# Second set of gathered-row slots for the expert ring, with the gather, transpose and output-gather schedules re-indexed by pair and parity

A Trainium2 kernel in raw Bass, reviewed for correctness before it was run.

## The reference

~~~python
import numpy as np
import jax
import jax.numpy as jnp
def _softmax(x, axis=-1):
    return jax.nn.softmax(x, axis=axis)
def _gelu(x):
    return jax.nn.gelu(x, approximate=True)
def _silu(x):
    return jax.nn.silu(x)
def _sigmoid(x):
    return jax.nn.sigmoid(x)
def _layernorm(x, axis=-1, eps=1e-05):
    m = jnp.mean(x, axis=axis, keepdims=True)
    v = jnp.var(x, axis=axis, keepdims=True)
    return (x - m) / jnp.sqrt(v + eps)
def _scatter_add(tgt, idx, src, axis=0):
    return tgt.at[idx].add(src)
def _segment_sum(src, seg, n):
    return jax.ops.segment_sum(src, seg, n)
kernel_name = 'mk_adaln_d1_jaxref_r8_0be8da'
def setup_inputs(seed: int=0):
    np.random.seed(seed)
    _w = jnp.asarray
    def _L0_attn_setup():
        import jax, jax.numpy as jnp
        import numpy as np
        D = 128
        DR = 128
        FFN = 512
        K = 4
        B, T = (2, 512)
        CHUNK = 64
        EPS = 1e-06
        def rmsnorm(x, w):
            return x * jax.lax.rsqrt(jnp.mean(x * x, axis=-1, keepdims=True) + EPS) * w
        def lin(x, w):
            return jnp.einsum('btd,od->bto', x, w)
        def causal_conv(h, w, b):
            hc = jnp.transpose(h, (0, 2, 1))
            out = jax.lax.conv_general_dilated(hc, w, window_strides=(1,), padding=[(K - 1, 0)], dimension_numbers=('NCH', 'OIH', 'NCH'), feature_group_count=D)
            return jnp.transpose(out, (0, 2, 1)) + b
        def chunked_scan(a, v):
            b, s, d = a.shape
            pad = -s % CHUNK
            af = jnp.pad(a, ((0, 0), (0, pad), (0, 0)), constant_values=1.0)
            vf = jnp.pad(v, ((0, 0), (0, pad), (0, 0)))
            n = (s + pad) // CHUNK
            dc = af.reshape(b, n, CHUNK, d)
            vc = vf.reshape(b, n, CHUNK, d)
            cum_decay = jnp.exp(jnp.cumsum(jnp.log(jnp.clip(dc, 1e-10)), axis=2))
            intra = cum_decay * jnp.cumsum(vc / jnp.clip(cum_decay, 1e-10), axis=2)
            def step(state, xs):
                cd, it = xs
                cs = it + cd * state[:, None, :]
                return (cs[:, -1], cs)
            _, states = jax.lax.scan(step, jnp.zeros((b, d), jnp.float32), (jnp.transpose(cum_decay, (1, 0, 2, 3)), jnp.transpose(intra, (1, 0, 2, 3))))
            return jnp.transpose(states, (1, 0, 2, 3)).reshape(b, n * CHUNK, d)[:, :s]
        key = jax.random.key(seed)
        ks = jax.random.split(key, 8)
        s = lambda k, shape, scale: jax.random.normal(k, shape, jnp.float32) * scale
        db = np.zeros((DR,), np.float32)
        q = DR // 4
        db[:q] = -2.2
        db[q:3 * q] = 0.0
        db[3 * q:] = 4.6
        return {'x': s(ks[0], (B, T, D), 1.0), 'pre_norm_w': jnp.ones((D,), jnp.float32), 'conv_w': s(ks[1], (D, 1, K), 0.3), 'conv_b': jnp.zeros((D,), jnp.float32), 'w_a': s(ks[2], (DR, D), 0.02), 'w_i': s(ks[3], (DR, D), 0.02), 'w_v': s(ks[4], (DR, D), 0.02), 'out_proj_w': s(ks[5], (D, DR), 0.02), 'decay_bias': jnp.asarray(db), 'ffn_norm_w': jnp.ones((D,), jnp.float32), 'w_gate_up': s(ks[6], (2 * FFN, D), 0.02), 'w_down': s(ks[7], (D, FFN), 0.02)}
    _L0_attn_in = _L0_attn_setup()
    def _L0_ffn_setup():
        import jax, jax.numpy as jnp
        import numpy as np
        B, S, H, F, E, K = (4, 512, 128, 512, 8, 2)
        LN_EPS = 1e-05
        key = jax.random.key(seed)
        kx, kr, k1, k2 = jax.random.split(key, 4)
        x = jax.random.normal(kx, (B, S, H), dtype=jnp.float32)
        gamma = jnp.ones((H,), jnp.float32)
        beta = jnp.zeros((H,), jnp.float32)
        Wr = jax.random.normal(kr, (H, E), jnp.float32) * 0.02
        br = jnp.zeros((E,), jnp.float32)
        W1 = jax.random.normal(k1, (E, H, F), jnp.float32) * (1.0 / np.sqrt(H))
        b1 = jnp.zeros((E, F), jnp.float32)
        W2 = jax.random.normal(k2, (E, F, H), jnp.float32) * (1.0 / np.sqrt(F))
        b2 = jnp.zeros((E, H), jnp.float32)
        return {'x': x, 'gamma': gamma, 'beta': beta, 'Wr': Wr, 'br': br, 'W1': W1, 'b1': b1, 'W2': W2, 'b2': b2}
    _L0_ffn_in = _L0_ffn_setup()
    _L0_c = _w((lambda *s: np.random.randn(*s).astype(np.float32) * 0.05)(8, 128))
    _L0_wmod = _w((lambda *s: np.random.randn(*s).astype(np.float32) * 0.05)(128, 6 * 128) * 128 ** (-0.5))
    _d = {'L0_attn_x': _L0_attn_in['x'], 'L0_attn_pre_norm_w': _L0_attn_in['pre_norm_w'], 'L0_attn_conv_w': _L0_attn_in['conv_w'], 'L0_attn_conv_b': _L0_attn_in['conv_b'], 'L0_attn_w_a': _L0_attn_in['w_a'], 'L0_attn_w_i': _L0_attn_in['w_i'], 'L0_attn_w_v': _L0_attn_in['w_v'], 'L0_attn_out_proj_w': _L0_attn_in['out_proj_w'], 'L0_attn_decay_bias': _L0_attn_in['decay_bias'], 'L0_attn_ffn_norm_w': _L0_attn_in['ffn_norm_w'], 'L0_attn_w_gate_up': _L0_attn_in['w_gate_up'], 'L0_attn_w_down': _L0_attn_in['w_down'], 'L0_ffn_gamma': _L0_ffn_in['gamma'], 'L0_ffn_beta': _L0_ffn_in['beta'], 'L0_ffn_Wr': _L0_ffn_in['Wr'], 'L0_ffn_br': _L0_ffn_in['br'], 'L0_ffn_W1': _L0_ffn_in['W1'], 'L0_ffn_b1': _L0_ffn_in['b1'], 'L0_ffn_W2': _L0_ffn_in['W2'], 'L0_ffn_b2': _L0_ffn_in['b2'], 'L0_c': _L0_c, 'L0_wmod': _L0_wmod}
    _x0 = _d['L0_attn_x']
    _d['L0_attn_x'] = jax.random.normal(jax.random.fold_in(jax.random.key(seed), 1), (8, 512, 128), dtype=_x0.dtype)
    del _x0
    return _d
def reference(L0_attn_x, L0_attn_pre_norm_w, L0_attn_conv_w, L0_attn_conv_b, L0_attn_w_a, L0_attn_w_i, L0_attn_w_v, L0_attn_out_proj_w, L0_attn_decay_bias, L0_attn_ffn_norm_w, L0_attn_w_gate_up, L0_attn_w_down, L0_ffn_gamma, L0_ffn_beta, L0_ffn_Wr, L0_ffn_br, L0_ffn_W1, L0_ffn_b1, L0_ffn_W2, L0_ffn_b2, L0_c, L0_wmod):
    def _L0_attn_ref(x, pre_norm_w, conv_w, conv_b, w_a, w_i, w_v, out_proj_w, decay_bias, ffn_norm_w, w_gate_up, w_down):
        import jax, jax.numpy as jnp
        import numpy as np
        D = 128
        DR = 128
        FFN = 512
        K = 4
        B, T = (2, 512)
        CHUNK = 64
        EPS = 1e-06
        def rmsnorm(x, w):
            return x * jax.lax.rsqrt(jnp.mean(x * x, axis=-1, keepdims=True) + EPS) * w
        def lin(x, w):
            return jnp.einsum('btd,od->bto', x, w)
        def causal_conv(h, w, b):
            hc = jnp.transpose(h, (0, 2, 1))
            out = jax.lax.conv_general_dilated(hc, w, window_strides=(1,), padding=[(K - 1, 0)], dimension_numbers=('NCH', 'OIH', 'NCH'), feature_group_count=D)
            return jnp.transpose(out, (0, 2, 1)) + b
        def chunked_scan(a, v):
            b, s, d = a.shape
            pad = -s % CHUNK
            af = jnp.pad(a, ((0, 0), (0, pad), (0, 0)), constant_values=1.0)
            vf = jnp.pad(v, ((0, 0), (0, pad), (0, 0)))
            n = (s + pad) // CHUNK
            dc = af.reshape(b, n, CHUNK, d)
            vc = vf.reshape(b, n, CHUNK, d)
            cum_decay = jnp.exp(jnp.cumsum(jnp.log(jnp.clip(dc, 1e-10)), axis=2))
            intra = cum_decay * jnp.cumsum(vc / jnp.clip(cum_decay, 1e-10), axis=2)
            def step(state, xs):
                cd, it = xs
                cs = it + cd * state[:, None, :]
                return (cs[:, -1], cs)
            _, states = jax.lax.scan(step, jnp.zeros((b, d), jnp.float32), (jnp.transpose(cum_decay, (1, 0, 2, 3)), jnp.transpose(intra, (1, 0, 2, 3))))
            return jnp.transpose(states, (1, 0, 2, 3)).reshape(b, n * CHUNK, d)[:, :s]
        h = rmsnorm(x, pre_norm_w)
        h = causal_conv(h, conv_w, conv_b)
        a = jax.nn.sigmoid(lin(h, w_a) + decay_bias)
        i_gate = jax.nn.sigmoid(lin(h, w_i))
        v = lin(h, w_v)
        input_signal = jnp.sqrt(jnp.clip(1.0 - a * a, 1e-08)) * (i_gate * v)
        rec_out = chunked_scan(a, input_signal).astype(x.dtype)
        x = x + lin(rec_out, out_proj_w)
        hn = rmsnorm(x, ffn_norm_w)
        gu = lin(hn, w_gate_up)
        gate, up = (gu[..., :FFN], gu[..., FFN:])
        x = x + lin(jax.nn.silu(gate) * up, w_down)
        return x
    def _L0_ffn_ref(x, gamma, beta, Wr, br, W1, b1, W2, b2):
        import jax, jax.numpy as jnp
        import numpy as np
        B, S, H, F, E, K = (4, 512, 128, 512, 8, 2)
        LN_EPS = 1e-05
        residual = x
        mu = jnp.mean(x, axis=-1, keepdims=True)
        var = jnp.var(x, axis=-1, keepdims=True)
        xn = (x - mu) * jax.lax.rsqrt(var + LN_EPS) * gamma + beta
        probs = jax.nn.softmax(xn @ Wr + br, axis=-1)
        scores, idx = jax.lax.top_k(probs, K)
        def expert_fn(w):
            W1_e, b1_e, W2_e, b2_e = w
            return jax.nn.relu(xn @ W1_e + b1_e) @ W2_e + b2_e
        full = jax.lax.map(expert_fn, (W1, b1, W2, b2))
        full = jnp.moveaxis(full, 0, 2)
        c = jnp.einsum('ef,efh->eh', jax.nn.relu(b1), W2) + b2
        c_total = c.sum(axis=0)
        sel_full = jnp.take_along_axis(full, idx[..., None], axis=2)
        c_sel = c[idx]
        output = jnp.sum(scores[..., None] * (sel_full - c_sel + c_total), axis=2)
        return residual + output
    x = L0_attn_x
    mod = (_silu(L0_c) @ L0_wmod).reshape(L0_c.shape[0], 6, 1, -1)
    sa, ca, ga, sb, cb, gb = (mod[:, 0], mod[:, 1], mod[:, 2], mod[:, 3], mod[:, 4], mod[:, 5])
    ga = (2 * (ga >= 0) - 1) * jnp.maximum(jnp.abs(ga), 0.25)
    gb = (2 * (gb >= 0) - 1) * jnp.maximum(jnp.abs(gb), 0.25)
    h = _layernorm(x, axis=-1) * (1 + ca) + sa
    x = x + ga * _L0_attn_ref(h, L0_attn_pre_norm_w, L0_attn_conv_w, L0_attn_conv_b, L0_attn_w_a, L0_attn_w_i, L0_attn_w_v, L0_attn_out_proj_w, L0_attn_decay_bias, L0_attn_ffn_norm_w, L0_attn_w_gate_up, L0_attn_w_down)
    h = _layernorm(x, axis=-1) * (1 + cb) + sb
    x = x + gb * _L0_ffn_ref(h, L0_ffn_gamma, L0_ffn_beta, L0_ffn_Wr, L0_ffn_br, L0_ffn_W1, L0_ffn_b1, L0_ffn_W2, L0_ffn_b2)
    return x
_drawn_inputs = setup_inputs
def setup_inputs(seed=0):
    import zlib
    import numpy as np
    out = dict(_drawn_inputs(seed))
    spreads = {'L0_attn_pre_norm_w': (1.0, 0.6),
     'L0_attn_conv_b': (0.0, 0.8),
     'L0_attn_ffn_norm_w': (1.0, 0.6),
     'L0_ffn_gamma': (1.0, 0.6),
     'L0_ffn_beta': (0.0, 2.0),
     'L0_ffn_br': (0.0, 0.8),
     'L0_ffn_b1': (0.0, 2.0),
     'L0_ffn_b2': (0.0, 1.467)}
    factors = {'L0_attn_conv_w': 8.0,
     'L0_attn_w_a': 8.0,
     'L0_attn_w_i': 8.0,
     'L0_attn_w_v': 8.0,
     'L0_attn_out_proj_w': 8.0,
     'L0_attn_decay_bias': 8.0,
     'L0_attn_w_gate_up': 8.0,
     'L0_attn_w_down': 8.0,
     'L0_ffn_Wr': 4.693,
     'L0_ffn_W1': 4.382}
    for name, (base, spread) in spreads.items():
        noise = np.random.default_rng([zlib.crc32(name.encode()), seed]).standard_normal(out[name].shape)
        drawn = base * np.exp(spread * noise) if base else spread * noise
        out[name] = jnp.asarray(drawn.astype(out[name].dtype))
    for name, factor in factors.items():
        out[name] = (out[name] * factor).astype(out[name].dtype)
    return out
~~~

## The kernel before

This version passed the check below.

Parts that the change does not touch are left out, as marked.

~~~python
import math
from contextlib import ExitStack
import concourse.bass as bass
from concourse import mybir
F32 = mybir.dt.float32
BF16 = mybir.dt.bfloat16
U32 = mybir.dt.uint32
I32 = mybir.dt.int32
ALU = mybir.AluOpType
ACT = mybir.ActivationFunctionType
AX_X = mybir.AxisListType.X
P = 128
CHUNK = 64
TAPS = 4
TOP = 2
WAYS = 2
RING = 8
Y_RING = 4
W1_RING, LAG = 4, 3
LN_EPS = 1e-5
RMS_EPS = 1e-6
A_MIN = 1e-10
LOG_A_MIN = math.log(A_MIN)
OM_MIN = 1e-8
GATE_MIN = 0.25
SA, CA, GA, SB, CB, GB = range(6)
RES, TMP, SCR, CONV, AA, II, OM, LL, CD, EE = range(10)
F_RES, F_TMP, F_SILU, F_XN, F_IN, F_ACT = 0, 1, 2, 4, 5, 6
F_XNT = F_ACT + 3
LN_AT = (0, 2, 2)
def layer_kernel(nc, x, cT, wmod, conv_w, conv_b, pre_w, w_aT, w_iT, w_vT, out_wT, decay_b, ffn_w, w_guT, w_dT,
                 gamma, beta, w_r, b_r, w1, b1_by_feature, w2, b2, ident, scan_mask, iota, partition_id, out):
    B, T, D = x.shape
    E, _, F = w1.shape
    NT = T // P
    TT = B * NT
    G = B // WAYS
    FC = F // P
    GC = w_guT.shape[1] // P // 2
    NC = T // CHUNK
    HALVES = 2
    HT, HB = TT // HALVES, B // HALVES
    HS = -(-((TOP * HT * P + E * (P - 1)) // P) // RING) * RING
    ST = HALVES * HS
    HQ, QN = HS // RING, ST // RING
    assert QN - HQ - 1 == HB
    mods_dram = nc.dram_tensor("mods_scratch", [B, 6 * D], F32, kind="Internal").ap()
    shift_dram = nc.dram_tensor("shift_scratch", [1, E * D], F32, kind="Internal").ap()
    xn_dram = [nc.dram_tensor(f"xn_scratch{h}", [HT * P, D], F32, kind="Internal").ap() for h in range(HALVES)]
    y_dram = [nc.dram_tensor(f"y_scratch{h}", [HS * P, D], F32, kind="Internal").ap() for h in range(HALVES)]
    with ExitStack() as ctx:
        def sb(name, shape, dt=F32):
            return ctx.enter_context(nc.sbuf_tensor(name, shape, dt))
        def sem(name):
            return ctx.enter_context(nc.semaphore(name))
        def sems(name, n):
            return [sem(f"{name}{i}") for i in range(n)]
        banks = [ctx.enter_context(nc.psum_tensor(f"bank{i}", [P, 512], F32)) for i in range(8)]
        xs = sb("xs", [P, B, NT, D])
# ... lines 60 to 68 left out
        br_row = sb("br_row", [P, E])
        ident_sb = sb("ident_sb", [P, P])
        mask_sb = sb("mask_sb", [P, T])
        iota_sb = sb("iota_sb", [P, P])
# ... lines 73 to 77 left out
        b1_cols = sb("b1_cols", [P, E, FC])
        work = [sb(f"mixer{p}", [P, 10, T]) for p in range(WAYS)] + [sb(f"ffn{p}", [P, 10, T]) for p in range(WAYS)]
        mix_buf, ffn_buf = work[:WAYS], work[WAYS:]
        padded = [sb(f"padded{p}", [P, TAPS - 1 + T]) for p in range(WAYS)]
        h_next = [sb(f"h_next{p}", [P, T]) for p in range(WAYS)]
# ... lines 83 to 93 left out
        best = sb("best", [P, TT, 8])
        best_at = sb("best_at", [P, TT, 8], U32)
        at_f = sb("at_f", [P, TOP, TT])
        count_bf = sb("count_bf", [P, TT, E], BF16)
        b2_small = sb("b2_small", [1, E * D])
        before = sb("before", [P, P], BF16)
        ones_bf = sb("ones_bf", [P, P], BF16)
        tile_mask = sb("tile_mask", [P, E, HT])
        tile_sum, tile_end = sb("tile_sum", [P, E, HT]), sb("tile_end", [P, E, HT])
        cap_i, cap_r = sb("cap_i", [P, HALVES, E], I32), sb("cap_r", [P, HALVES, E], I32)
        cap_f, cap_end, cap_start = (sb(n, [P, HALVES, E]) for n in ("cap_f", "cap_end", "cap_start"))
        pos_f, pos = sb("pos_f", [P, TOP, TT]), sb("pos", [P, TOP, TT], U32)
        low_u, high_u = sb("low_u", [P, TOP, TT], U32), sb("high_u", [P, TOP, TT], U32)
        low_f, high_f = sb("low_f", [P, TOP, TT]), sb("high_f", [P, TOP, TT])
        tile_no = sb("tile_no", [P, HT], BF16)
        zeros_bf = sb("zeros_bf", [P, 2 * HS], BF16)
        token_f, token_of = sb("token_f", [P, ST]), sb("token_of", [P, ST], U32)
        expert_of = sb("expert_of", [1, ST], U32)
        x_at = sb("x_at", [P, 2, RING // 2], U32)
        y_at = sb("y_at", [P, 2, TOP * NT], U32)
        def flat(w, a, n, rows=P):
            return work[w][0:rows, a:a + -(-n // T), :].rearrange("p a t -> p (a t)")[:, 0:n]
        wmod_sb = flat(3, CD, 6 * D)
        mods_small = flat(0, CD, 6 * D, B)
        gate_sign = flat(1, CD, D, B)
        csum = flat(1, 0, E * D, 1)
        ctot = flat(1, 4, D, 1)
        b1_relu = flat(1, 6, E * FC)
        rank = work[1][:, 4, T // 2:T // 2 + HT * E].rearrange("p (t e) -> p t e", t=HT)
        tile_cmp = work[1][0:1, 6, 64:64 + HS * E].rearrange("p (s e) -> p s e", e=E)
        tile_start, expert_f, expert_c = (work[1][0:1, 7, i * HS:(i + 1) * HS] for i in range(3))
        chosen, picked = (work[0][:, 9, i * TOP * HT * E:(i + 1) * TOP * HT * E].rearrange(
            "p (k t e) -> p k t e", k=TOP, t=HT) for i in range(2))
        hot_slot = flat(0, 0, TOP * HT * P // 2).bitcast(BF16).rearrange("p (k t s) -> p k t s", k=TOP, t=HT)
        token_part = flat(0, 4, TOP * HT * HS).bitcast(BF16).rearrange("p (k t a s) -> p k t a s", k=TOP, t=HT, a=2)
        hot_tile = flat(0, 7, TOP * HT * HS // 2).bitcast(BF16).rearrange("p (k t s) -> p k t s", k=TOP, t=HT)
        x_slots = [work[1][:, 8 + r // 4, (r % 4) * D:(r % 4 + 1) * D] for r in range(RING)]
        xT_sb = [work[1][:, 5, r * P:(r + 1) * P] for r in range(2)]
        w1_now = [h[:] for h in h_next] + [work[1][:, 2 + r, :] for r in range(2)]
        hT_sb = [h[:] for h in turned]
        y_sb = [work[3][:, 8, r * D:(r + 1) * D] for r in range(Y_RING)]
        y_got = [[work[2][:, 2 + 2 * h + k, :] for k in range(TOP)] for h in range(2)]
        mixed = [work[3][:, 4 + h, :] for h in range(2)]
        x_loaded, mods_loaded, xn_free = sems("x_loaded", WAYS), sems("mods_loaded", WAYS), sems("xn_free", WAYS)
        cond_loaded, small_loaded, mixer_w_loaded = sem("cond_loaded"), sem("small_loaded"), sem("mixer_w_loaded")
        ffn_w_loaded, expert_w_loaded, rows_loaded = sem("ffn_w_loaded"), sem("expert_w_loaded"), sem("rows_loaded")
        b2_loaded = sem("b2_loaded")
        consts_set, taps_ready, pads_zero = sem("consts_set"), sem("taps_ready"), sem("pads_zero")
        cond_act, mods_mm, mods_step, mods_stored = sem("cond_act"), sem("mods_mm"), sem("mods_step"), sem("mods_stored")
        ln_stats, ln_mv, ln_var, ln_rstd = (sems(n, 3) for n in ("ln_stats", "ln_mv", "ln_var", "ln_rstd"))
        xhat = sems("xhat", 3)
        h_ready = sem("h_ready")
        rms_sum, rms_var, rms_rstd = (sems(n, 2) for n in ("rms_sum", "rms_var", "rms_rstd"))
        hr_ready, hrT_mm, hrT_copied = sem("hr_ready"), sem("hrT_mm"), sem("hrT_copied")
        conv_step = sem("conv_step")
# ... lines 149 to 152 left out
        log_decay, log_clip, inv_decay, decay = (sem(n) for n in ("log_decay", "log_clip", "inv_decay", "decay"))
        u_ready, w_ready, csum_ready = sem("u_ready"), sem("w_ready"), sem("csum_ready")
        ends_ready, state_ready, with_state, rec_ready = (
            sem(n) for n in ("ends_ready", "state_ready", "with_state", "rec_ready"))
        proj_mm, x2_ready = sem("proj_mm"), sem("x2_ready")
        hn_ready, hnT_mm, hnT_copied = sem("hn_ready"), sem("hnT_mm"), sem("hnT_copied")
        gate_mm, up_mm, silu_ready, act_ready = sem("gate_mm"), sem("up_mm"), sem("silu_ready"), sem("act_ready")
        down_mm, ffn_gated, x1_ready = sem("down_mm"), sem("ffn_gated"), sem("x1_ready")
        x2_gated, xg_ready, res_kept = sem("x2_gated"), sem("xg_ready"), sem("res_kept")
        h2_ready, h2_free, base_ready, xn_ready = (sem(n) for n in ("h2_ready", "h2_free", "base_ready", "xn_ready"))
        xnT_mm, xnT_copied, router_mm = sem("xnT_mm"), sem("xnT_copied"), sem("router_mm")
        logits_ready, shifted, exp_ready = sem("logits_ready"), sem("shifted"), sem("exp_ready")
        b1_relu_ready, shift_mm, shift_ready, shift_stored, shift_loaded = (
            sem(n) for n in ("b1_relu_ready", "shift_mm", "shift_ready", "shift_stored", "shift_loaded"))
        dve_step, counts_ready, ranks_mm, pos_ready, experts_ready = (
            sem(n) for n in ("dve_step", "counts_ready", "ranks_mm", "pos_ready", "experts_ready"))
        hot_ready, table_full, tokens_ready = sem("hot_ready"), sem("table_full"), sem("tokens_ready")
        x_at_ready = sem("x_at_ready")
        x_gathered, y_stored = sems("x_gathered", RING), sems("y_stored", Y_RING)
        xT_mm, xT_copied, w1_placed, hT_mm, hT_ready, y_mm, y_ready = (
            sem(n) for n in ("xT_mm", "xT_copied", "w1_placed", "hT_mm", "hT_ready", "y_mm", "y_ready"))
        pos_at_ready, y_gathered, out_stored = (sems(n, 2) for n in ("pos_at_ready", "y_gathered", "out_stored"))
        mix_first, mix_both, mix_gated, out_ready = (
            sems(n, 2) for n in ("mix_first", "mix_both", "mix_gated", "out_ready"))
        block = ctx.enter_context(nc.Block())
        DOWN_BANK = (0, 4)
        hr_buf = [buf[:, TMP] for buf in mix_buf]
        def ways(g):
            return () if g is None else range(WAYS)
        def seq(g, p):
            return g * WAYS + p + 1
        def in_rounds(eng, round_of, beside_last=()):
            round_of(0, None, None)
            round_of(1, 0, None)
            with eng.Fori(2, G) as g:
                round_of(g, g - 1, g - 2)
            round_of(None, G - 1, G - 2)
            round_of(None, None, G - 1, beside_last)
        def x_of(g, p):
            return xs[:, bass.ds(g * WAYS + p, 1)].rearrange("p b n d -> p (b n) d")
        def at_place(beside, place):
            if place < len(beside) and beside[place]:
                beside[place]()
        def wait_apart(eng, settled, count, s, value):
# ... lines 197 to 199 left out
            eng.wait_ge(s, value)
        def after_first(s, n):
            return not isinstance(s, int) or s >= n
        def tiles(ap):
            return ap.rearrange("p (n d) -> p n d", d=D)
        def each_tile(row, n=NT):
            return row.unsqueeze(1).to_broadcast([P, n, row.shape[-1]])
        @block.sync
        def _(sp):
            sp.dma_start(cT_sb[:], cT).then_inc(cond_loaded, 16)
            sp.dma_start(wmod_sb, wmod).then_inc(cond_loaded, 16)
            for p in range(WAYS):
                sp.dma_start(xs[:, p], x[p].rearrange("(n p) d -> p n d", p=P)).then_inc(x_loaded[p], 16)
            for dst, src in ((ident_sb[:], ident), (conv_sb[:], conv_w), (convb_sb[:], conv_b), (prew_sb[:], pre_w),
                             (decay_sb[:], decay_b), (ffnw_sb[:], ffn_w), (mask_sb[:], scan_mask.to_broadcast([P, T]))):
                sp.dma_start(dst, src).then_inc(small_loaded, 16)
# ... lines 216 to 239 left out
            for h in range(HALVES):
                with sp.Fori(h * G // 2, (h + 1) * G // 2) as g:
                    for p in range(WAYS):
                        sp.wait_ge(xn_ready, seq(g, p))
                        sp.dma_start(xn_dram[h][bass.ds((g * WAYS + p - h * HB) * T, T)].rearrange(
                            "(n p) d -> p n d", p=P), tiles(ffn_buf[p][:, F_XN])).then_inc(xn_free[p], 16)
            sp.wait_ge(shift_ready, 1)
            sp.dma_start(shift_dram, csum).then_inc(shift_stored, 16)
            sp.wait_ge(shift_stored, 16)
            sp.dma_start(shift_rows[:].rearrange("p e d -> p (e d)"),
                         shift_dram.to_broadcast([P, E * D])).then_inc(shift_loaded, 16)
            def store_y(half, q):
                for r in range(RING):
                    sp.wait_ge(y_ready, q * RING + r + 1)
                    sp.dma_start(y_dram[half][bass.ds((q * RING + r - half * HS) * P, P)],
                                 y_sb[r % Y_RING]).then_inc(y_stored[r % Y_RING], 16)
            def store_out(i, h):
                b = i * 2 + h
                sp.wait_ge(out_ready[h], i + 1)
                sp.dma_start(out[bass.ds(b, 1)].rearrange("b t d -> (b t) d").rearrange("(n p) d -> p n d", p=P),
                             tiles(mixed[h])).then_inc(out_stored[h], 16)
            with sp.Fori(0, HQ) as q:
                store_y(0, q)
            store_y(1, HQ)
            with sp.Fori(0, HB // 2) as i:
                for h in range(2):
                    store_y(1, HQ + 1 + i * 2 + h)
                    store_out(i, h)
            with sp.Fori(HB // 2, B // 2) as i:
                for h in range(2):
                    store_out(i, h)
# ... lines 271 to 273 left out
        def _(pe):
# ... lines 275 to 282 left out
            def turn(src, bank, done):
                for n in range(NT):
                    mm = pe.transpose(banks[bank][:, n * P:(n + 1) * P], src[:, n * P:(n + 1) * P], ident_sb[:])
                mm.then_inc(done, 1)
            def gate_up(g, chunks):
# ... lines 288 to 307 left out
            def turn_group(g, srcs, ready, done, copied):
                for p in ways(g):
# ... lines 310 to 312 left out
                    turn(srcs[p], 0, done)
            def round_of(n, a, b, beside=()):
                if b is not None:
                    pe.wait_ge(rows_loaded, 16 * 7)
# ... lines 317 to 362 left out
            def ranks(h):
                pe.wait_ge(counts_ready, h + 1)
                pe.wait_ge(*((tokens_ready, h) if h else (x2_ready, B)))
                counts = count_bf[:, h * HT:(h + 1) * HT].rearrange("p t e -> p (t e)")
                pe.matmul(banks[3 - h][:, 0:HT * E], before[:], counts, start=True, stop=True)
                pe.matmul(banks[3 - h][:, HT * E:2 * HT * E], ones_bf[:], counts,
                          start=True, stop=True).then_inc(ranks_mm, 1)
            def table(h):
                to = banks[2 + h][:, 0:2 * HS]
                pe.wait_ge(hot_ready, h + 1)
                pe.matmul(to, ones_bf[:], zeros_bf[:], start=True, stop=False)
                for k in range(TOP):
                    for t in range(HT):
                        pe.matmul(to, hot_slot[:, k, t], token_part[:, k, t].rearrange("p a s -> p (a s)"),
                                  start=False, stop=False)
                pe.matmul(to, ones_bf[:], zeros_bf[:], start=False, stop=True).then_inc(table_full, 1)
            def shift_products():
                pe.wait_ge(b1_relu_ready, 1)
                pe.wait_ge(expert_w_loaded, 32)
                for e in range(E):
                    half, at = divmod(e * D, 512)
                    for c in range(FC):
                        mm = pe.matmul(banks[5 + half][0:1, at:at + D], b1_relu[:, e * FC + c:e * FC + c + 1],
                                       w2_sb[:, e, c], start=(c == 0), stop=(c == FC - 1))
                mm.then_inc(shift_mm, 1)
            def first_table():
                table(0)
                shift_products()
            in_rounds(pe, round_of, (lambda: ranks(0), first_table))
            pe.wait_ge(experts_ready, 1)
            pe.wait_ge(shift_ready, 1)
            def turn_x(q, r):
                s = q * RING + r
                pe.wait_ge(x_gathered[r], q * 16 + 16)
                if after_first(s, 2):
                    pe.wait_ge(xT_copied, s - 1)
                pe.transpose(banks[4 + r % 2][:, 0:P], x_slots[r], ident_sb[:]).then_inc(xT_mm, 1)
            def expert(s):
                return pe.value_load(expert_of[0:1, bass.ds(s, 1)], min_val=0, max_val=E - 1)
            def first(q, r):
                s = q * RING + r
                pe.wait_ge(xT_copied, s + 1)
                pe.wait_ge(w1_placed, s + 1)
                if after_first(s, 2):
                    pe.wait_ge(hT_ready, s - 1)
                for c in range(FC):
                    mm = pe.matmul(banks[r % 2][:, c * P:(c + 1) * P], w1_now[r % W1_RING][:, c * P:(c + 1) * P],
                                   xT_sb[r % 2], start=True, stop=True)
                mm.then_inc(hT_mm, 1)
            def second(q, r):
                s = q * RING + r
                e = expert(s)
                pe.wait_ge(hT_ready, s + 1)
                if after_first(s, 2):
                    pe.wait_ge(y_ready, s - 1)
                for c in range(FC):
                    mm = pe.matmul(banks[6 + r % 2][:, 0:D], hT_sb[r % 2][:, c * P:(c + 1) * P],
                                   w2_sb[:, bass.ds(e, 1), c].rearrange("p e d -> p (e d)"),
                                   start=(c == 0), stop=(c == FC - 1))
                mm.then_inc(y_mm, 1)
            stages = (turn_x, first, second)
            for s in range(2 * RING):
                for lag, stage in enumerate(stages):
                    if s >= lag:
                        stage(*divmod(s - lag, RING))
                if s == 3:
                    ranks(1)
            table(1)
            pe.wait_ge(experts_ready, 2)
            with pe.Fori(2, QN) as q:
                for r in range(RING):
                    for lag, stage in enumerate(stages):
                        stage(q if r >= lag else q - 1, (r - lag) % RING)
            for s in range(ST, ST + 2):
                for lag, stage in enumerate(stages):
                    if s - lag < ST:
                        stage(*divmod(s - lag, RING))
        @block.scalar
        def _(act):
            act.wait_ge(cond_loaded, 32)
            nc.scalar.activation(cT_sb[:], cT_sb[:], ACT.Silu).then_inc(cond_act, 1)
            for h in range(2):
                act.wait_ge(mods_mm, h + 1)
                nc.scalar.copy(mods_small[:, h * 3 * D:(h + 1) * 3 * D], banks[h][0:B, 0:3 * D]).then_inc(mods_step, 1)
            act.wait_ge(small_loaded, 16 * 7)
            def mean_square(g, k, src, ready):
                for p in ways(g):
                    act.wait_ge(ready, seq(g, p))
                    for n in range(NT):
                        ins = nc.scalar.activation(tiles(mix_buf[p][:, (TMP, EE)[k]])[:, n], tiles(src[p])[:, n], ACT.Square,
                                                   scale=D ** -0.5, accum_out=sumsq[k * WAYS + p][:, n:n + 1])
                    ins.then_inc(rms_sum[k], 1)
            def over_rms(g, k, src, done):
                for p in ways(g):
                    act.wait_ge(rms_rstd[k], seq(g, p))
# ... lines 458 to 471 left out
            h0, x2 = [h[:] for h in h_next], [buf[:, F_IN] for buf in ffn_buf]
            def round_of(n, a, b, beside=()):
                at_place(beside, 0)
                silu(b, range(2, GC))
# ... lines 476 to 522 left out
                if b is not None:
                    act.wait_ge(router_mm, seq(b, WAYS - 1))
                    nc.scalar.copy(probs[:, bass.ds(b * (WAYS * NT), WAYS * NT)].rearrange("p n e -> p (n e)"),
                                   banks[1][:, 0:WAYS * NT * E]).then_inc(logits_ready, 1)
            def softmax_exp(h):
# ... lines 528 to 532 left out
            def relu_b1():
                act.wait_ge(rows_loaded, 16 * 7)
                act.wait_ge(xg_ready, B)
                nc.scalar.activation(b1_relu, b1_cols[:].rearrange("p e c -> p (e c)"),
                                     ACT.Relu).then_inc(b1_relu_ready, 1)
            in_rounds(act, round_of, (first_softmax, relu_b1))
            softmax_exp(1)
            def copy_x(q, r):
                act.wait_ge(xT_mm, q * RING + r + 1)
                nc.scalar.copy(xT_sb[r % 2], banks[4 + r % 2][:, 0:P]).then_inc(xT_copied, 1)
            def relu_h(q, r):
                s = q * RING + r
                e = act.value_load(expert_of[0:1, bass.ds(s, 1)], min_val=0, max_val=E - 1)
                act.wait_ge(hT_mm, s + 1)
                for c in range(FC):
                    at = slice(c * P, (c + 1) * P)
                    ins = nc.scalar.activation(hT_sb[r % 2][:, at], banks[r % 2][:, at], ACT.Relu,
                                               bias=b1_cols[:, bass.ds(e, 1), c])
                ins.then_inc(hT_ready, 1)
            act.wait_ge(experts_ready, 1)
            for s in range(2 * RING):
                copy_x(*divmod(s, RING))
                if s >= 1:
                    relu_h(*divmod(s - 1, RING))
            act.wait_ge(experts_ready, 2)
            with act.Fori(2, QN) as q:
                for r in range(RING):
                    copy_x(q, r)
                    relu_h(q if r >= 1 else q - 1, (r - 1) % RING)
            relu_h(QN - 1, RING - 1)
        @block.vector
        def _(dve):
# ... lines 565 to 653 left out
            def xn(p):
                return ffn_buf[p][:, F_XN]
            def round_of(n, a, b, beside=()):
                gated(b, range(2))
                at_place(beside, 0)
# ... lines 659 to 881 left out
            def expert(s):
                return dve.value_load(expert_of[0:1, bass.ds(s, 1)], min_val=0, max_val=E - 1)
            def place_w1(q, r):
                s = q * RING + r
                e = expert(s)
                if after_first(s, W1_RING):
                    dve.wait_ge(hT_mm, s + 1 - W1_RING)
                nc.vector.tensor_copy(w1_now[r % W1_RING],
                                      w1_sb[:, bass.ds(e, 1)].rearrange("p e f -> p (e f)")).then_inc(w1_placed, 1)
                return e
            def add_shift(q, r, e):
                s = q * RING + r
                dve.wait_ge(y_mm, s + 1)
                if not after_first(s, 1):
                    dve.wait_ge(shift_loaded, 16)
                    dve.wait_ge(base_ready, B)
                    for p in range(WAYS):
                        dve.wait_ge(xn_free[p], 16 * (G + 1))
                if after_first(s, Y_RING):
                    dve.wait_ge(y_stored[r % Y_RING], (q * (RING // Y_RING) + r // Y_RING) * 16)
                nc.vector.tensor_tensor(y_sb[r % Y_RING], banks[6 + r % 2][:, 0:D],
                                        shift_rows[:, bass.ds(e, 1)].rearrange("p e d -> p (e d)"),
                                        ALU.add).then_inc(y_ready, 1)
            def weigh_first(i, h):
                b = i * 2 + h
                dve.wait_ge(y_gathered[h], (i + 1) * (TOP * NT * 16))
                dve.wait_ge(out_stored[h], (i + 1) * 16)
                for n in range(NT):
                    ins = nc.vector.tensor_scalar(tiles(mixed[h])[:, n], tiles(y_got[h][0])[:, n],
                                                  best[:, bass.ds(b * NT + n, 1), 0], None, ALU.mult)
                ins.then_inc(mix_first[h], 1)
            def add_second(i, h):
                b = i * 2 + h
                dve.wait_ge(mix_first[h], i + 1)
                for n in range(NT):
                    ins = nc.vector.scalar_tensor_tensor(
                        out=tiles(mixed[h])[:, n], in0=tiles(y_got[h][1])[:, n],
                        scalar=best[:, bass.ds(b * NT + n, 1), 1], in1=tiles(mixed[h])[:, n], op0=ALU.mult,
                        op1=ALU.add)
                ins.then_inc(mix_both[h], 1)
            def gate(i, h):
                dve.wait_ge(mix_both[h], i + 2)
                nc.vector.tensor_tensor(tiles(mixed[h]), tiles(mixed[h]),
                                        mods[:, bass.ds(i * 2 + h, 1), GB].to_broadcast([P, NT, D]),
                                        ALU.mult).then_inc(mix_gated[h], 1)
            def add_base(i, h):
                dve.wait_ge(mix_gated[h], i + 1)
                nc.vector.tensor_tensor(tiles(mixed[h]), tiles(mixed[h]),
                                        xs[:, bass.ds(i * 2 + h, 1)].rearrange("p b n d -> p (b n) d"),
                                        ALU.add).then_inc(out_ready[h], 1)
            mix_steps = (weigh_first, add_second, gate, add_base)
            def ring_pass(q, beside=()):
                experts = []
                for r in range(RING):
                    experts.append(place_w1(q, r))
                    if r >= LAG:
                        add_shift(q, r - LAG, experts[r - LAG])
                    elif after_first(q, 1):
                        add_shift(q - 1, r - LAG + RING, expert(q * RING + r - LAG))
                    at_place(beside, r)
            ring_pass(0, (lambda: softmax(1), lambda: best_of(1), lambda: choose(1), None, lambda: tile_ends(1),
                          lambda: starts(1), lambda: slots(1), lambda: positions(1)))
            ring_pass(1, (lambda: tile_experts(1), lambda: hot_slots(1, 0), None, lambda: hot_slots(1, 1),
                          None, lambda: hot_tiles(1)))
            tokens(1)
            with dve.Fori(2, HQ + 1) as q:
                ring_pass(q)
            with dve.Fori(0, HB // 2) as i:
                for h in range(2):
                    ring_pass(HQ + 1 + i * 2 + h, (None,) * (RING - len(mix_steps)) + tuple(
                        (lambda step=step: step(i, h)) for step in mix_steps))
            for r in range(RING - LAG, RING):
                add_shift(QN - 1, r, expert((QN - 1) * RING + r))
            with dve.Fori(HB // 2, B // 2) as i:
                for h in range(2):
                    for step in mix_steps:
                        step(i, h)
        @block.gpsimd
        def _(pool):
            pool.wait_ge(consts_set, 1)
            def inverse_root(g, part, src, eps, start, mid, done):
                for p in ways(g):
                    at = part * WAYS + p
                    pool.wait_ge(start, seq(g, p))
                    nc.gpsimd.tensor_tensor(var_eps[at][:], src[at], eps[:], ALU.add).then_inc(mid, 1)
                for p in ways(g):
                    at = part * WAYS + p
                    pool.wait_ge(mid, seq(g, p))
                    nc.gpsimd.tensor_tensor(rstd[at][:], var_eps[at][:], neg_half[:], ALU.pow).then_inc(done, 1)
            def layer_norm(g, k):
# ... lines 972 to 974 left out
            def row(g, p, k):
                return mods[:, bass.ds(g * WAYS + p, 1), k].to_broadcast([P, NT, D])
            def round_of(n, a, b, beside=()):
                layer_norm(n, 0)
                for p in ways(a):
                    pool.wait_ge(scale_in, seq(a, p))
                    pool.wait_ge(iv_ready, seq(a, p))
                    nc.gpsimd.tensor_tensor(mix_buf[p][:, II], mix_buf[p][:, II], mix_buf[p][:, OM],
                                            ALU.mult).then_inc(u_ready, 1)
                for p in ways(a):
                    pool.wait_ge(with_state, seq(a, p))
                    pool.wait_ge(decay, seq(a, p))
                    nc.gpsimd.tensor_tensor(mix_buf[p][:, AA], mix_buf[p][:, LL], mix_buf[p][:, CD],
                                            ALU.mult).then_inc(rec_ready, 1)
# ... lines 989 to 993 left out
                at_place(beside, 1)
                for p in ways(b):
                    pool.wait_ge(h2_ready, seq(b, p))
                    nc.gpsimd.tensor_tensor(tiles(ffn_buf[p][:, F_TMP]), tiles(ffn_buf[p][:, F_RES]), row(b, p, GB),
                                            ALU.mult).then_inc(h2_free, 1)
                for p in ways(b):
                    wait_apart(pool, consts_set, 1, h2_free, seq(b, p) + WAYS)
                    nc.gpsimd.tensor_tensor(x_of(b, p), x_of(b, p), tiles(ffn_buf[p][:, F_TMP]),
                                            ALU.add).then_inc(base_ready, 1)
                for p in ways(a):
                    pool.wait_ge(x2_ready, seq(a, p))
                    nc.gpsimd.tensor_tensor(tiles(mix_buf[p][:, II]), tiles(ffn_buf[p][:, F_IN]), row(a, p, GA),
                                            ALU.mult).then_inc(x2_gated, 1)
                for p in ways(a):
                    wait_apart(pool, consts_set, 1, x2_gated, seq(a, p))
                    nc.gpsimd.tensor_tensor(x_of(a, p), x_of(a, p), tiles(mix_buf[p][:, II]),
                                            ALU.add).then_inc(xg_ready, 1)
            half = RING // 2
            def gather_x(half_no, q, h):
                at = x_at[:, h]
                if after_first(q, 1):
                    for r in range(half):
                        pool.wait_ge(x_gathered[h * half + r], q * 16)
                    pool.wait_ge(xT_mm, (q - 1) * RING + (h + 1) * half)
                nc.gpsimd.tensor_copy(at, token_of[:, bass.ds(q * RING + h * half, half)]).then_inc(x_at_ready, 1)
                wait_apart(pool, tokens_ready, 1, x_at_ready, q * 2 + h + 1)
                for r in range(half):
                    pool.indirect_dma_start(
                        x_slots[h * half + r], None, xn_dram[half_no],
                        bass.IndirectOffsetOnAxis(ap=at[:, r:r + 1], axis=0)).then_inc(x_gathered[h * half + r], 16)
            def first_rows():
                pool.wait_ge(tokens_ready, 1)
                for p in range(WAYS):
                    pool.wait_ge(xn_free[p], 16 * (G // 2 + 1))
                gather_x(0, 0, 0)
            in_rounds(pool, round_of, (first_rows, lambda: gather_x(0, 0, 1)))
            def gather_y(half_no, i, h, k):
                at = y_at[:, h]
                if k == 0:
                    pool.wait_ge(mix_both[h], i + 1)
                    nc.gpsimd.tensor_copy(at.rearrange("p (k n) -> p k n", k=TOP),
                                          pos[:, :, bass.ds((i * 2 + h) * NT, NT)]).then_inc(pos_at_ready[h], 1)
                    wait_apart(pool, tokens_ready, 1, pos_at_ready[h], i + 1)
                for n in range(NT):
                    pool.indirect_dma_start(
                        tiles(y_got[h][k])[:, n], None, y_dram[half_no],
                        bass.IndirectOffsetOnAxis(ap=at[:, k * NT + n:k * NT + n + 1], axis=0)
                    ).then_inc(y_gathered[h], 16)
            with pool.Fori(1, HQ) as q:
                for h in range(2):
                    gather_x(0, q, h)
            pool.wait_ge(tokens_ready, 2)
            for p in range(WAYS):
                pool.wait_ge(xn_free[p], 16 * (G + 1))
            for h in range(2):
                gather_x(1, HQ, h)
            for r in range(Y_RING):
                pool.wait_ge(y_stored[r], (HS // Y_RING) * 16)
            with pool.Fori(0, HB // 2) as i:
                for h in range(2):
                    for k in range(TOP):
                        gather_x(1, HQ + 1 + i * 2 + h, k)
                        gather_y(0, i, h, k)
            for r in range(Y_RING):
                pool.wait_ge(y_stored[r], (ST // Y_RING) * 16)
            with pool.Fori(HB // 2, B // 2) as i:
                for h in range(2):
                    for k in range(TOP):
                        gather_y(1, i, h, k)
def kernel(**inputs):
    import numpy as _np
    import concourse.bacc as _bacc
    from concourse.bass_utils import run_bass_kernel_spmd as _run
    def a(name):
        return _np.asarray(inputs["L0_" + name])
    def rows(v, n):
        return v.reshape(n, -1)
    w1, w2, b1 = a("ffn_W1"), a("ffn_W2"), a("ffn_b1")
    E, D, F = w1.shape
    T = a("attn_x").shape[1]
    arrays = {
# ... lines 1075 to 1103 left out
    for name, v in arrays.items():
        v = _np.ascontiguousarray(v)
        given[f"in_{name}"] = v
        aps[name] = nc.dram_tensor(f"in_{name}", v.shape, mybir.dt.from_np(v.dtype), kind="ExternalInput").ap()
    shape = a("attn_x").shape
    aps["out"] = nc.dram_tensor("out_0", shape, F32, kind="ExternalOutput").ap()
    layer_kernel(nc, **aps)
    r = _run(nc, [given], core_ids=[0])
    return r.results[0]["out_0"]
~~~

## The change

The change lets the row gathers run a whole pass ahead of the TensorE transposes. It adds a second set of eight slots, in the two leading rows of the first FFN work buffer, which the author treats as free once the last base sum is done. Each parity has its own index table and its own gather semaphores, so a pass waits only for the pass two earlier. The TensorE loop now covers two passes per trip, and GpSimd gathers y for a batch before it gathers the x rows of a later pass.

~~~diff
--- before.py
+++ after.py
@@ -108,9 +108,9 @@
         tile_no = sb("tile_no", [P, HT], BF16)
         zeros_bf = sb("zeros_bf", [P, 2 * HS], BF16)
         token_f, token_of = sb("token_f", [P, ST]), sb("token_of", [P, ST], U32)
         expert_of = sb("expert_of", [1, ST], U32)
-        x_at = sb("x_at", [P, 2, RING // 2], U32)
+        x_at = sb("x_at", [P, 2, 2, RING // 2], U32)
         y_at = sb("y_at", [P, 2, TOP * NT], U32)
         def flat(w, a, n, rows=P):
             return work[w][0:rows, a:a + -(-n // T), :].rearrange("p a t -> p (a t)")[:, 0:n]
         wmod_sb = flat(3, CD, 6 * D)
@@ -126,9 +126,9 @@
             "p (k t e) -> p k t e", k=TOP, t=HT) for i in range(2))
         hot_slot = flat(0, 0, TOP * HT * P // 2).bitcast(BF16).rearrange("p (k t s) -> p k t s", k=TOP, t=HT)
         token_part = flat(0, 4, TOP * HT * HS).bitcast(BF16).rearrange("p (k t a s) -> p k t a s", k=TOP, t=HT, a=2)
         hot_tile = flat(0, 7, TOP * HT * HS // 2).bitcast(BF16).rearrange("p (k t s) -> p k t s", k=TOP, t=HT)
-        x_slots = [work[1][:, 8 + r // 4, (r % 4) * D:(r % 4 + 1) * D] for r in range(RING)]
+        x_slots = [[work[w][:, a + r // 4, (r % 4) * D:(r % 4 + 1) * D] for r in range(RING)] for w, a in ((1, 8), (2, 0))]
         xT_sb = [work[1][:, 5, r * P:(r + 1) * P] for r in range(2)]
         w1_now = [h[:] for h in h_next] + [work[1][:, 2 + r, :] for r in range(2)]
         hT_sb = [h[:] for h in turned]
         y_sb = [work[3][:, 8, r * D:(r + 1) * D] for r in range(Y_RING)]
@@ -167,9 +167,10 @@
         dve_step, counts_ready, ranks_mm, pos_ready, experts_ready = (
             sem(n) for n in ("dve_step", "counts_ready", "ranks_mm", "pos_ready", "experts_ready"))
         hot_ready, table_full, tokens_ready = sem("hot_ready"), sem("table_full"), sem("tokens_ready")
         x_at_ready = sem("x_at_ready")
-        x_gathered, y_stored = sems("x_gathered", RING), sems("y_stored", Y_RING)
+        x_gathered = [sems(f"x_gathered{par}_", RING) for par in range(2)]
+        y_stored = sems("y_stored", Y_RING)
         xT_mm, xT_copied, w1_placed, hT_mm, hT_ready, y_mm, y_ready = (
             sem(n) for n in ("xT_mm", "xT_copied", "w1_placed", "hT_mm", "hT_ready", "y_mm", "y_ready"))
         pos_at_ready, y_gathered, out_stored = (sems(n, 2) for n in ("pos_at_ready", "y_gathered", "out_stored"))
         mix_first, mix_both, mix_gated, out_ready = (
@@ -390,28 +391,28 @@
                 shift_products()
             in_rounds(pe, round_of, (lambda: ranks(0), first_table))
             pe.wait_ge(experts_ready, 1)
             pe.wait_ge(shift_ready, 1)
-            def turn_x(q, r):
-                s = q * RING + r
-                pe.wait_ge(x_gathered[r], q * 16 + 16)
+            def turn_x(pair, par, r):
+                s = (pair * 2 + par) * RING + r
+                pe.wait_ge(x_gathered[par][r], pair * 16 + 16)
                 if after_first(s, 2):
                     pe.wait_ge(xT_copied, s - 1)
-                pe.transpose(banks[4 + r % 2][:, 0:P], x_slots[r], ident_sb[:]).then_inc(xT_mm, 1)
+                pe.transpose(banks[4 + r % 2][:, 0:P], x_slots[par][r], ident_sb[:]).then_inc(xT_mm, 1)
             def expert(s):
                 return pe.value_load(expert_of[0:1, bass.ds(s, 1)], min_val=0, max_val=E - 1)
-            def first(q, r):
-                s = q * RING + r
+            def first(pair, par, r):
+                s = (pair * 2 + par) * RING + r
                 pe.wait_ge(xT_copied, s + 1)
                 pe.wait_ge(w1_placed, s + 1)
                 if after_first(s, 2):
                     pe.wait_ge(hT_ready, s - 1)
                 for c in range(FC):
                     mm = pe.matmul(banks[r % 2][:, c * P:(c + 1) * P], w1_now[r % W1_RING][:, c * P:(c + 1) * P],
                                    xT_sb[r % 2], start=True, stop=True)
                 mm.then_inc(hT_mm, 1)
-            def second(q, r):
-                s = q * RING + r
+            def second(pair, par, r):
+                s = (pair * 2 + par) * RING + r
                 e = expert(s)
                 pe.wait_ge(hT_ready, s + 1)
                 if after_first(s, 2):
                     pe.wait_ge(y_ready, s - 1)
@@ -419,25 +420,28 @@
                     mm = pe.matmul(banks[6 + r % 2][:, 0:D], hT_sb[r % 2][:, c * P:(c + 1) * P],
                                    w2_sb[:, bass.ds(e, 1), c].rearrange("p e d -> p (e d)"),
                                    start=(c == 0), stop=(c == FC - 1))
                 mm.then_inc(y_mm, 1)
+            def pass_of(s):
+                return s // (2 * RING), s // RING % 2, s % RING
             stages = (turn_x, first, second)
             for s in range(2 * RING):
                 for lag, stage in enumerate(stages):
                     if s >= lag:
-                        stage(*divmod(s - lag, RING))
+                        stage(*pass_of(s - lag))
                 if s == 3:
                     ranks(1)
             table(1)
             pe.wait_ge(experts_ready, 2)
-            with pe.Fori(2, QN) as q:
-                for r in range(RING):
+            with pe.Fori(1, QN // 2) as pair:
+                for s in range(2 * RING):
                     for lag, stage in enumerate(stages):
-                        stage(q if r >= lag else q - 1, (r - lag) % RING)
+                        before_it, par, r = pass_of(s - lag)
+                        stage(pair + before_it if before_it else pair, par, r)
             for s in range(ST, ST + 2):
                 for lag, stage in enumerate(stages):
                     if s - lag < ST:
-                        stage(*divmod(s - lag, RING))
+                        stage(*pass_of(s - lag))
         @block.scalar
         def _(act):
             act.wait_ge(cond_loaded, 32)
             nc.scalar.activation(cT_sb[:], cT_sb[:], ACT.Silu).then_inc(cond_act, 1)
@@ -1008,26 +1012,27 @@
                     wait_apart(pool, consts_set, 1, x2_gated, seq(a, p))
                     nc.gpsimd.tensor_tensor(x_of(a, p), x_of(a, p), tiles(mix_buf[p][:, II]),
                                             ALU.add).then_inc(xg_ready, 1)
             half = RING // 2
-            def gather_x(half_no, q, h):
-                at = x_at[:, h]
-                if after_first(q, 1):
+            def gather_x(half_no, pair, par, h):
+                q = pair * 2 + par
+                at, gathered = x_at[:, par, h], x_gathered[par][h * half:(h + 1) * half]
+                if after_first(q, 2):
                     for r in range(half):
-                        pool.wait_ge(x_gathered[h * half + r], q * 16)
-                    pool.wait_ge(xT_mm, (q - 1) * RING + (h + 1) * half)
+                        pool.wait_ge(gathered[r], pair * 16)
+                    pool.wait_ge(xT_mm, (q - 2) * RING + (h + 1) * half)
                 nc.gpsimd.tensor_copy(at, token_of[:, bass.ds(q * RING + h * half, half)]).then_inc(x_at_ready, 1)
                 wait_apart(pool, tokens_ready, 1, x_at_ready, q * 2 + h + 1)
                 for r in range(half):
                     pool.indirect_dma_start(
-                        x_slots[h * half + r], None, xn_dram[half_no],
-                        bass.IndirectOffsetOnAxis(ap=at[:, r:r + 1], axis=0)).then_inc(x_gathered[h * half + r], 16)
+                        x_slots[par][h * half + r], None, xn_dram[half_no],
+                        bass.IndirectOffsetOnAxis(ap=at[:, r:r + 1], axis=0)).then_inc(gathered[r], 16)
             def first_rows():
                 pool.wait_ge(tokens_ready, 1)
                 for p in range(WAYS):
                     pool.wait_ge(xn_free[p], 16 * (G // 2 + 1))
-                gather_x(0, 0, 0)
-            in_rounds(pool, round_of, (first_rows, lambda: gather_x(0, 0, 1)))
+                gather_x(0, 0, 0, 0)
+            in_rounds(pool, round_of, (first_rows, lambda: gather_x(0, 0, 0, 1)))
             def gather_y(half_no, i, h, k):
                 at = y_at[:, h]
                 if k == 0:
                     pool.wait_ge(mix_both[h], i + 1)
@@ -1038,23 +1043,31 @@
                     pool.indirect_dma_start(
                         tiles(y_got[h][k])[:, n], None, y_dram[half_no],
                         bass.IndirectOffsetOnAxis(ap=at[:, k * NT + n:k * NT + n + 1], axis=0)
                     ).then_inc(y_gathered[h], 16)
-            with pool.Fori(1, HQ) as q:
+            pool.wait_ge(base_ready, B)
+            for h in range(2):
+                gather_x(0, 0, 1, h)
+            with pool.Fori(1, HQ // 2) as pair:
+                for par in range(2):
+                    for h in range(2):
+                        gather_x(0, pair, par, h)
+            if HQ % 2:
                 for h in range(2):
-                    gather_x(0, q, h)
+                    gather_x(0, HQ // 2, 0, h)
             pool.wait_ge(tokens_ready, 2)
             for p in range(WAYS):
                 pool.wait_ge(xn_free[p], 16 * (G + 1))
-            for h in range(2):
-                gather_x(1, HQ, h)
+            for q in range(HQ, HQ + 2):
+                for h in range(2):
+                    gather_x(1, *divmod(q, 2), h)
             for r in range(Y_RING):
                 pool.wait_ge(y_stored[r], (HS // Y_RING) * 16)
-            with pool.Fori(0, HB // 2) as i:
-                for h in range(2):
-                    for k in range(TOP):
-                        gather_x(1, HQ + 1 + i * 2 + h, k)
-                        gather_y(0, i, h, k)
+            for b in range(HB):
+                for k in range(TOP):
+                    gather_y(0, *divmod(b, 2), k)
+                    if HQ + 2 + b < QN:
+                        gather_x(1, *divmod(HQ + 2 + b, 2), k)
             for r in range(Y_RING):
                 pool.wait_ge(y_stored[r], (ST // Y_RING) * 16)
             with pool.Fori(HB // 2, B // 2) as i:
                 for h in range(2):
~~~

## The check

The check is the build for the chip, then a run in the instruction-level simulator with its race detector on. The run must end, and the outputs must be finite and agree with the reference within bounds. The ways it can end:

A. it passes
B. a data race: two accesses to the same memory (SBUF, PSUM or DRAM) that nothing orders, a PSUM bank conflict among them
C. a semaphore race: a wait that different increments can meet, or an increment or clear that is not ordered with a wait and can change what the wait sees
D. deadlock or hang: instructions wait on each other for ever, whether the build finds the cycle, the simulator stops, or the run times out
E. NaN or inf turns up in an output or on the way
F. wrong values: finite, but they differ from the reference by more than the check allows
G. a read of memory that was never written or still holds another tile's data, or an access out of bounds
H. the build refuses the kernel: no space, an operand or instruction that the hardware rules do not allow, or a check of the builder such as low-precision accumulation
I. the chip stops the program with an error

## The review, before the run

Sizes: B=8, NT=4, G=4, HT=16, HS=40, ST=80, HQ=5, QN=10, HB=4.

**New slot memory (least trusted).** `x_slots[1]` is `work[2][:, 0:2]`, that is `F_RES` and `F_TMP` of `ffn_buf[0]`. With h=0 the gather fills all of row 0 (`F_RES`); with h=1 it fills row 1 (`F_TMP`).

The first gather into it, `gather_x(0, 0, 1, h)`, has q=1. `after_first(q, 2)` is therefore false and no slot wait is made. The only guard on the old contents is `pool.wait_ge(base_ready, B)`.

`base_ready` is incremented by GpSimd itself. It proves that `F_TMP = F_RES * GB` and the add into `xs` are complete, so GpSimd's own reads are covered. It does not cover other readers of h2.

h2 in `F_RES` is also the input of the third layer norm, whose normalised rows become `F_XN`. The statistics are ordered, because `layer_norm` on GpSimd waits for them. The normalising read comes after GpSimd's `ln_rstd[2]`, on another engine, most likely VectorE.

No `layer_norm` call is visible after `at_place(beside, 1)`, so GpSimd must issue the reciprocal root before the `h2_free` and `base_ready` steps. GpSimd can then finish `base_ready` for batches 6 and 7 without knowing whether `xhat[2]` of batch 6 has read `F_RES`.

Other waits that could close the gap:
- `tokens_ready` ≥ 1 helps only if VectorE runs `tokens(0)` after that normalising read. `first_rows` sits at GpSimd's place 0, apparently ahead of the third norm. If so, `tokens(0)` must precede the read, or the earlier version would have deadlocked.
- `xn_free[p]` ≥ 16*(G//2+1) covers only the first two groups.
- `xn_free[p]` ≥ 16*(G+1) would prove the read, since the store follows `xn_ready`. It comes only after the gathers of passes 1 to 4.
- `xT_mm` is not waited on for q=1.

That leaves a DMA write against a VectorE read of `F_RES` with nothing between them. The omitted VectorE code could still supply an order, so this is not certain.

**Gather order.** The calls run q=0; 1; 2,3 (one loop trip); 4; 5,6; then 7,8,9 beside y batches 0 to 2. Each (q,h) occurs once and in order, so `x_at_ready` ≥ q*2+h+1 is exact.

**Slot reuse.** For q≥2, `gathered[r]` ≥ pair*16 equals the number of earlier gathers on that parity. `xT_mm` ≥ (q-2)*8+(h+1)*4 proves that the old rows were transposed. `x_at[:, par, h]` is rewritten only after its DMAs land. Each `x_gathered` semaphore has one DMA in flight, in line with the advice of the Trainium skill's DMA page: one semaphore per in-flight slot.

**TensorE indices.** `pass_of(-1)` is (-1,1,7) and `pass_of(-2)` is (-1,1,6), which give s = 16*pair-1 and 16*pair-2. Static passes 0 and 1, pairs 1 to 4 and the two-step tail cover s=0..79 once. `turn_x` waits for pair*16+16, which matches.

**Deadlock.** q=4 needs `xT_mm` ≥ 24, and passes 0 to 2 do not need the later gathers. q=6 needs 40. Both y gathers of batch 0 are issued before `gather_x` of q=8, which is the first to need pass 6. VectorE's `weigh_first` in pass 6 can therefore proceed. Batches 1 to 3 shift the same way: `mix_both[h]` ≥ 2 comes from passes 6 and 7. Nothing circular was found.

**Other memory.** `y_got` uses rows 2 to 5 of `work[2]`, so it is clear of the new slots. `mixed` and `y_sb` are in `work[3]`. `xn_dram` halves and `token_of` keep their guards: `tokens_ready` 2 and full `xn_free` precede q=5.

**Build and numerics.** Eight more semaphores appear affordable. The longer TensorE body adds only similar expressions. Operand shapes, dtypes and arithmetic are unchanged.

Chances: A 0.27, B 0.62, C 0.02, D 0.03, E 0.01, F 0.02, G 0.01, H 0.02, I 0.00.

Forecast: B

## The result

The version failed with a data race.

~~~text
RaceCondition: Single-core race (core 0)
WRITE(ffn0) without proper synchronization with prior op READ(ffn0) which is DVE instruction #646, but this WRITE is only synchronized with DVE instructions through #645. The current op is SDMA packets on SWDGE queue 0 (qPoolDynamic) engines 0,1,2,3,4,5,6,7,8,9,10,11,12,13,14,15 (#8 on engine 0).
Prior Instruction I-5390 : DVE TensorScalarPtr wait:S[ln_mv2]>=7 out=[dt.float32@ffn0_set+2048:[[5120, 128], [1, 128]]] in=[dt.float32@ffn0_set:[[5120, 128], [1, 128]], dt.float32@mv4_set:[[8, 128], [1, 1]], dt.float32@gamma_row_set:[[128, 128], [1, 128]]] op0=AluOpType.subtract reverse0=False op1=AluOpType.mult reverse1=False apply_transpose=False is_tensor_scalar_addr=False is_scalar_tensor_tensor=True is_tensor_tensor_scan=False negate_second_output=False 
Current Instruction I-7696 :  PL DMACopy out=[dt.float32@ffn0_set:[[5120, 128], [1, 128]]] in=[dt.float32@xn_scratch0_set:[[128, 2048], [1, 128]], dt.uint32@x_at_set+8:[[16, 128], [1, 1]], R[Pool_last_index_7694]] queue=qPoolDynamic mode=Copy oob_is_err=True cce_op=AluOpType.bypass single_packet=False ant_dge_precooked=False  update:S[x_gathered1_0]+=16
~~~

## The repair

A later version passed the same check. Against the failing version:

~~~diff
--- before.py
+++ after.py
@@ -1038,18 +1038,19 @@
                     pool.wait_ge(mix_both[h], i + 1)
                     nc.gpsimd.tensor_copy(at.rearrange("p (k n) -> p k n", k=TOP),
                                           pos[:, :, bass.ds((i * 2 + h) * NT, NT)]).then_inc(pos_at_ready[h], 1)
                     wait_apart(pool, tokens_ready, 1, pos_at_ready[h], i + 1)
                 for n in range(NT):
                     pool.indirect_dma_start(
                         tiles(y_got[h][k])[:, n], None, y_dram[half_no],
                         bass.IndirectOffsetOnAxis(ap=at[:, k * NT + n:k * NT + n + 1], axis=0)
                     ).then_inc(y_gathered[h], 16)
+            pool.wait_ge(xn_ready, B)
             pool.wait_ge(base_ready, B)
             for h in range(2):
                 gather_x(0, 0, 1, h)
             with pool.Fori(1, HQ // 2) as pair:
                 for par in range(2):
                     for h in range(2):
                         gather_x(0, pair, par, h)
             if HQ % 2:
                 for h in range(2):
~~~

## Why

**The fault.** The change gives the gathers a second slot set with `for w, a in ((1, 8), (2, 0))`. Its second entry is rows 0 and 1 of `work[2]`, and `work[2]` is `ffn_buf[0]`. Those rows are `F_RES` and `F_TMP`. The four slots of `h` = 0 tile the whole 512 columns of `F_RES`.

The first gather into that set is `gather_x(0, 0, 1, h)`, so q = 1. `if after_first(q, 2):` is false, and no slot wait is made. The fresh guard on the old contents is `pool.wait_ge(base_ready, B)`.

`base_ready` is raised by GpSimd itself, at the end of the `x_of(b, p)` addition. It covers GpSimd's multiply that reads `F_RES` and the addition that reads `F_TMP`. It does not show that another engine's reads of the finished `F_RES` are done.

**The message.** The offsets count elements: `x_at_set+8` with a row of 16 is parity 1, h 0, r 0. The write is therefore the first DMA of `gather_x(0, 0, 1, 0)`, and `x_gathered1_0` agrees.

The prior operation reads the first 128 columns of `ffn0`, which is `F_RES`. It writes at element 2048 = 4 × 512, which is row `F_XN`. Its operands are `mv4` and `gamma_row`, with subtract then mult. `mv4` fits part 2, p = 0. Its wait, `S[ln_mv2]>=7`, is `seq(3, 0)`, the last group, batch 6. So VectorE is forming the normalised row of batch 6 from `F_RES` while GpSimd may start the gather that overwrites it.

That read is VectorE instruction #646. All the waits GpSimd had passed, `tokens_ready` and `base_ready` among them, ordered the write only after VectorE through #645. The missing order is exactly this read and whatever follows it.

In the earlier version no gather wrote rows 0 and 1 of `work[2]`. Its rows 2 to 5 were taken by `y_got`, and those DMAs come after the `xn_free` wait of `16 * (G + 1)`.

**The repair.** It adds one line, `pool.wait_ge(xn_ready, B)`, before the first parity-1 gathers. The sync engine waits for `xn_ready` at `seq(g, p)` before it stores `F_XN`, so that semaphore marks a finished `F_XN`. The reported instruction is one of the steps that write `F_XN`. Value 8 is `seq(3, 1)`, all eight batches, so the `F_RES` reads that form `F_XN` have finished.

This is a real cure. It adds the happens-before edge that the reuse of the memory needs. The existing `base_ready` wait stays and covers GpSimd's own reads. The later full `xn_free` wait also implies the order, but it comes after the gathers of passes 1 to 4. The other lines shown in the repair are context and are unchanged. The re-indexing by pair and parity, the gather order and the TensorE loop stay as they were and passed with the repair.

**Not settled.** What #645 is, and which wait carried GpSimd that far, is in lines left out. The instruction that raises `xn_ready` is also left out. Whether `xn_ready` alone, without `base_ready`, would do was not run.

## On a chip

Yes, it can do harm: the gathered rows could land in `F_RES` while VectorE still reads batch 6, and the normalised rows, and so routing and expert inputs, would be wrong without an error. This rests on the code and on the Trainium skill's architecture overview, which says that engines run in parallel and are ordered only through semaphores. How often the timing would let it happen is not shown.

## The review in hindsight

The forecast was right in letter and place. The deciding step was "`base_ready` is incremented by GpSimd itself", followed by the search for another reader of `F_RES` and the weighing of `tokens_ready`, `xn_free` and `xT_mm` in turn. It named the engine, the row and batch 6, all of which the message confirms.

One detail was wrong. "The normalising read comes after GpSimd's `ln_rstd[2]`" does not fit the reported instruction, which waits for `S[ln_mv2]>=7` and takes `mv4` and `gamma_row` beside `F_RES`, not the reciprocal root. The argument that `tokens(0)` must precede the read, "or the earlier version would have deadlocked", leaned on that assumption. The lines that would have shown it are left out, and the conclusion drawn, that `tokens_ready` does not cover the read, agrees with the report.

## What to carry to other kernels

When a change places new slots in a buffer that looks free, list every engine that reads or writes the old contents, and find for each one a wait that its last access precedes. A semaphore raised by a compute instruction of the engine that issues the new DMA shows that its own compute reads up to that instruction are done, but says of another engine's reads no more than the waits it had already passed. The first use of a slot needs most care, because ring waits such as `after_first` are skipped there. A semaphore on the result computed from the old data, counted over all batches, is a guard to look for; it speaks for the reads that form that result, and any other reader must be checked separately.
